# A change to a kernel

A Trainium2 kernel in raw Bass. Each change is traced through the code before it is run; then its result is given, and at the end why.

## The inputs

From the reference program:

~~~python
kernel_name = 'mk_vit_tower_cls_d4_tok_img768_r4_d547cc'
~~~

The reference program's inputs, by name, type and shape:

~~~text
x: float32 [8, 3, 128, 128]
cls_tok: float32 [1, 1, 192]
L0_tok_w_patch: float32 [768, 192]
L0_tok_b_patch: float32 [192]
L0_tok_g1: float32 [192]
L0_tok_beta1: float32 [192]
L0_tok_w_qkv: float32 [192, 2304]
L0_tok_w_out: float32 [768, 192]
L0_tok_b_out: float32 [192]
L0_tok_g2: float32 [192]
L0_tok_beta2: float32 [192]
L0_tok_w_ff1: float32 [192, 768]
L0_tok_b_ff1: float32 [768]
L0_tok_w_ff2: float32 [768, 192]
L0_tok_b_ff2: float32 [192]
L0_attn_Wq: float32 [192, 768]
L0_attn_Wk: float32 [192, 768]
L0_attn_Wv: float32 [192, 384]
L0_attn_Wg: float32 [192, 384]
L0_attn_Wo: float32 [384, 192]
L0_attn_gn_weight: float32 [384]
L0_attn_gn_bias: float32 [384]
L0_ffn_router_w: float32 [16, 192]
L0_ffn_w1: float32 [192, 3072]
L0_ffn_w2: float32 [3072, 192]
L1_attn_W_Q: float32 [12, 192, 64]
L1_attn_b_Q: float32 [12, 64]
L1_attn_W_K: float32 [12, 192, 64]
L1_attn_b_K: float32 [12, 64]
L1_attn_W_V: float32 [12, 192, 64]
L1_attn_b_V: float32 [12, 64]
L1_attn_W_O: float32 [12, 64, 192]
L1_attn_b_O: float32 [192]
L1_ffn_router_w: float32 [192, 8]
L1_ffn_w1: float32 [8, 192, 768]
L1_ffn_w2: float32 [8, 768, 192]
L2_attn_w_qkv: float32 [576, 192]
L2_attn_b_qkv: float32 [576]
L2_attn_w_proj: float32 [192, 192]
L2_attn_b_proj: float32 [192]
L2_ffn_fc1_w: float32 [768, 192]
L2_ffn_fc1_b: float32 [768]
L2_ffn_fc2_w: float32 [192, 768]
L2_ffn_fc2_b: float32 [192]
L2_ffn_gate_pair: float32 [6, 2, 192]
L2_ffn_atom_in_w: float32 [5, 768, 192]
L2_ffn_atom_in_b: float32 [5, 768]
L2_ffn_atom_out_w: float32 [5, 192, 768]
L2_ffn_atom_out_b: float32 [5, 192]
L2_ffn_balance_bias: float32 [6, 2]
L3_attn_w_q: float32 [8, 192, 96]
L3_attn_w_k: float32 [8, 192, 96]
L3_attn_w_v: float32 [8, 192, 96]
L3_attn_w_o: float32 [8, 96, 192]
L3_attn_rel_emb: float32 [8, 199, 96, 1]
L3_ffn_slots: float32 [64, 192]
L3_ffn_scale: float32 [64]
L3_ffn_fc1_weight: float32 [64, 192, 768]
L3_ffn_fc1_bias: float32 [64, 768]
L3_ffn_fc2_weight: float32 [64, 768, 192]
L3_ffn_fc2_bias: float32 [64, 192]
L3_ffn_norm_weight: float32 [192]
~~~

## The kernel

This version passes the check below. Parts that the changes do not touch are left out, as marked.

~~~python
from contextlib import ExitStack
import numpy as np
import concourse.bass as bass
from concourse import mybir
F32 = mybir.dt.float32
BF16 = mybir.dt.bfloat16
I32 = mybir.dt.int32
ALU = mybir.AluOpType
ACT = mybir.ActivationFunctionType
AX = mybir.AxisListType
B = 8
PATCHES = 64
T = PATCHES + 1
N = B * T
HALF = N // 2
D = 192
KC, KP = 2, 96
MLP = 768
HC = MLP // 128
SLOTS = 64
# ... lines 21 to 24 left out
ENTRY_TOK = 0
ENTRY_MOE0 = 1
ENTRY_MOE1 = ENTRY_MOE0 + 4
# ... lines 28 to 34 stand in the diff
    b_patch=2, cls=2, g1=2, beta1=2, g2=2, beta2=2, tok_b_out=2, tok_b_ff1=6, tok_b_ff2=2,
    gn_w=3, gn_b=3, router0=KC * E0, b_q=6, b_k=6, b_o=2, router1=KC * E1,
    b_qkv=9, b_proj=2, fc1_b=6, fc2_b=2, gate_pair=KC * 2 * NCLS, balance=2 * NCLS,
    atom_in_b=ATOMS * HC, atom_out_b=2 * KC * NCLS,
    norm_w=2, slots=D, slot_scale=1, slot_b1=SLOTS * HC, slot_b2=KC * SLOTS,
)
PACKS = dict(
    tok=dict(w_patch=6 * D, wq=KC * 768, wk=KC * 768, wv=KC * 768, wo=6 * D),
    ret=dict(wq=KC * 768, wk=KC * 768, wv=KC * 384, wg=KC * 384, wo=3 * D,
             cos_q=T, sin_q=T, cos_k=T, sin_k=T, mask=6 * T, perm=128),
    rope=dict(wq=KC * 768, wk=KC * 768, wv=KC * 768, wo=6 * D, b_v=768,
              cos=T, sin=T, causal=T, perm=128),
    quant=dict(w_qkv=9 * D, w_proj=KC * 384),
    rel=dict(wq=KC * 768, wk=KC * 768, wv=KC * 768, wo=8 * D, emb=12 * 96, flip=T),
)
def offsets(fields):
    at, out = 0, {}
# ... lines 52 to 55 left out
LAST = 99
class Signal:
    def __init__(self, sem):
        self.sem, self.base, self.total = sem, 0, 0
    def take(self, total):
        part = Signal(self.sem)
        part.base, part.total = self.base, total
        self.base += total
        return part
    def at(self, n):
        assert 1 <= n <= self.total, (n, self.total)
        return self.sem, self.base + n
class Order:
    def __init__(self, sem):
        self.sem, self.n = sem, 0
    def settle(self, eng, ins):
        self.n += 1
        ins.then_inc(self.sem, 1)
        eng.wait_ge(self.sem, self.n)
class Env:
# ... lines 76 to 81 stand in the diff
        ap = ap.unsqueeze(1)
    return ap.to_broadcast(list(shape))
def norm_stage(e, gamma=None, beta=None, center=True):
    h, xc, sq, xn, std = e.h, e.xc, e.sq, e.xn, e.std
    h_ready = e.h_ready
# ... lines 87 to 90 left out
    def tensor(pe):
        for r in h_ready:
# ... lines 93 to 120 left out
    def scalar(act):
        act.wait_ge(*xc_ready.at(1))
        act.activation(sq[:, :, :], xc[:, :, :], ACT.Square).then_inc(sq_ready.sem, 1)
        act.wait_ge(*var_ps.at(1))
        act.activation(halves(std[:, :]), e.ps[0:KP, 2:4, 0:HALF], ACT.Sqrt, bias=e.eps[0:KP, :],
                       scale=1.0 / D).then_inc(std_ready.sem, 1)
    e.add(tensor=tensor, vector=vector, scalar=scalar)
def project_stage(e, units, ready, pack=None):
# ... lines 129 to 135 left out
        for i, (rows, parts, _, _) in enumerate(units):
# ... lines 137 to 143 left out
    def scalar(act):
        for i in range(0, n, 2):
            rows, _, dst, bias = units[i]
            act.wait_ge(*ps_ready.at(i + 1))
            act.activation(halves(dst), e.ps[0:rows, 2 * (i % 4):2 * (i % 4) + 2, 0:HALF], ACT.Identity,
                           bias=0.0 if bias is None else bias).then_inc(by_act.sem, 1)
    def vector(dve):
        for i in range(1, n, 2):
            rows, _, dst, bias = units[i]
# ... lines 153 to 156 left out
            else:
                dve.tensor_scalar(halves(dst), src, bias, None, ALU.add).then_inc(by_dve.sem, 1)
    e.add(tensor=tensor, scalar=scalar, vector=vector)
def rotate_stage(e, units, perm, ready):
# ... lines 161 to 188 left out
    def scalar(act):
        for i in range(n):
# ... lines 191 to 194 left out
            bias = units[i][1]
            act.activation(halves(x[:, i % 2, :]), e.ps[:, 2 * (i % 2):2 * (i % 2) + 2, 0:HALF], ACT.Identity,
                           bias=0.0 if bias is None else bias).then_inc(x_sb.sem, 1)
# ... lines 198 to 218 left out
    e.add(tensor=tensor, scalar=scalar, gpsimd=gpsimd, vector=vector)
def attention_stage(e, kind, wv, ready, q_of, k_of, heads, dv, scale, t0=0, b_v=None, causal=None, bias=None,
# ... lines 221 to 251 left out
    def tensor(pe):
# ... lines 253 to 282 left out
        def outputs(b):
# ... lines 284 to 287 left out
            for i in range(hh):
                for par in range(2):
                    h = 2 * i + par
                    rows = slice(64 * par, 64 * par + 64) if paired else slice(0, dv)
# ... lines 292 to 302 left out
    def scalar(act):
        def values(b):
# ... lines 305 to 309 left out
            if b_v is None:
                act.activation(dst, src, ACT.Copy).then_inc(v_sb.sem, 1)
# ... lines 312 to 407 left out
    e.add(tensor=tensor, scalar=scalar, gpsimd=gpsimd, vector=vector)
def out_stage(e, parts, ready, bias=None):
# ... lines 410 to 427 left out
    e.add(tensor=tensor, vector=vector)
    e.h_ready = [added.at(1)]
def ffn_stage(e, first, entries, func, bias=None, out_bias=None, expert_of=None, ready=(), add=None):
    n = entries * HC
    up_ps, acted = e.sig["ffn_up"].take(n), e.sig["ffn_act"].take(n)
    gated = e.sig["ffn_gated"].take(n) if expert_of else None
    down, added = e.sig["ffn_down"].take(n), e.sig["h_ready"].take(1)
# ... lines 435 to 439 left out
    def tensor(pe):
# ... lines 441 to 443 left out
        def up(c):
            entry = first + c // HC
            if c % HC == 0:
                pe.wait_ge(e.up_loaded[entry % RING], 16 * (entry // RING + 1))
            if c >= 2:
                pe.wait_ge(*acted.at(c - 1))
            w = e.w_up[:, entry % RING, :].rearrange("p (k n) -> p k n", k=KC)
            for u in range(2):
                for k in range(KC):
                    last = pe.matmul(e.ps[:, 2 * (c % 2) + u, 0:HALF], w[:, k, 128 * (c % HC):128 * (c % HC) + 128],
                                     halves(e.xn[:, k, :])[:, u, :], start=(k == 0), stop=(k == KC - 1))
            last.then_inc(up_ps.sem, 1)
        def dn(c):
            entry = first + c // HC
            if c % HC == 0:
                pe.wait_ge(e.down_loaded[entry % RING], 16 * (entry // RING + 1))
            pe.wait_ge(*hidden_ready.at(c + 1))
            w = e.w_down[:, entry % RING, :].rearrange("p (c n) -> p c n", c=HC)
            for j in range(KC):
                for u in range(2):
                    last = pe.matmul(e.ps[0:KP, 4 + 2 * j + u, 0:HALF], w[:, c % HC, KP * j:KP * j + KP],
                                     halves(e.hid[:, c % 3, :])[:, u, :], start=(c == 0), stop=(c == n - 1))
            last.then_inc(down.sem, 1)
# ... lines 467 to 471 left out
    def scalar(act):
        for c in range(n):
            act.wait_ge(*up_ps.at(c + 1))
            if c >= 3:
                act.wait_ge(*down.at(c - 2))
            act.activation(halves(e.hid[:, c % 3, :]), e.ps[:, 2 * (c % 2):2 * (c % 2) + 2, 0:HALF], func,
                           bias=0.0 if bias is None else bias[:, c:c + 1]).then_inc(acted.sem, 1)
    def vector(dve):
        if expert_of:
            for c in range(n):
                dve.wait_ge(*acted.at(c + 1))
                dve.tensor_tensor(e.hid[:, c % 3, :], e.hid[:, c % 3, :], e.gates[:, expert_of(c), :], ALU.mult)\
                   .then_inc(gated.sem, 1)
        dve.wait_ge(*down.at(n))
# ... lines 486 to 494 left out
    e.add(tensor=tensor, scalar=scalar, vector=vector)
    e.h_ready = [added.at(1)]
# ... lines 497 to 548 left out
    e.add(tensor=tensor, scalar=scalar, vector=vector)
def build(nc, a, scratch, out):
    e = Env()
    e.scratch = scratch
    with ExitStack() as ctx:
        def sb(name, shape, dt=F32):
            return ctx.enter_context(nc.sbuf_tensor(name, shape, dt))
        def sem(name):
            return ctx.enter_context(nc.semaphore(name))
        res_at, res_n = offsets(RESIDENT)
        pack_at = {k: offsets(v) for k, v in PACKS.items()}
        res = sb("resident_sb", [128, res_n])
        pack_buf = [sb("pack_a", [128, max(pack_at[k][1] for k in ("tok", "rope", "rel"))]),
                    sb("pack_b", [128, max(pack_at[k][1] for k in ("ret", "quant"))])]
        def field(name, rows=128):
            at, n = res_at[name]
            return res[0:rows, at:at + n]
        def packed(stage, name, rows=128):
            at, n = pack_at[stage][0][name]
# ... lines 568 to 575 stand in the diff
        e.qT, e.kT, e.oT = big
        e.big = big
        work = sb("work", [128, 4680])
        e.work = work
        def part(at, rows, shape):
            n = 1
            for s in shape:
                n *= s
            names = " ".join(f"d{i}" for i in range(len(shape)))
            return work[0:rows, at:at + n].rearrange(f"p ({names}) -> p {names}",
                                                     **{f"d{i}": s for i, s in enumerate(shape)})
        e.part = part
        e.z = part(0, T, [2, 2, 390])
        e.pt = part(1560, T, [2, 2, 390])
        e.vb = part(3120, T, [2, 768])
# ... lines 591 to 595 left out
        e.mx, e.rs = sb("row_max", [T, 2, 6]), sb("row_sum", [T, 2, 2, 6])
        e.rt_p, e.rt_left = sb("rt_p", [T, B, E0]), sb("rt_left", [T, B, E0])
        e.rt_m8, e.rt_sum = sb("rt_m8", [T, B, 8]), sb("rt_sum", [T, B])
        e.eps = sb("eps", [128, 1])
        e.qs, e.qs2, e.qi = sb("q_scalars", [128, 64]), sb("q_scalars2", [128, 8]), sb("q_int", [128, 1], I32)[:, :]
        e.mx12, e.fi = sb("q_rows", [T, 2, 4, PADC]), sb("q_rows_int", [T, 4, PADC], I32)
        e.v16 = sb("q_values", [T, 768], BF16)
        e.emb_sum = sb("emb_sum", [86, 12])
        e.ps = ctx.enter_context(nc.psum_tensor("ps", [128, 8, 512], F32))
        names = """mean_ps xc_ready sq_ready var_ps std_ready xn_ready proj_ps proj_by_act proj_by_dve
            rot_ps rot_x rot_swapped rot_cosed rot_sined rot_turned
            att_v_ps att_v_sb att_s_ps att_s_read att_z att_p att_r att_pn att_pt_ps att_pt_sb att_o_ps att_o_sb
            att_fill out_ps h_ready ffn_up ffn_act ffn_gated ffn_down
            rt_ps rt_z rt_p rt_g rt_rep_ps rt_rep_sb""".split() + EXTRA_SIGNALS
        e.sig = {n: Signal(sem(n)) for n in names}
# ... lines 611 to 616 stand in the diff
        e.down_loaded = [sem(f"down_loaded{i}") for i in range(RING)]
        e.up_used, e.down_used = [], []
        progs = dict(tensor=[], vector=[], scalar=[], gpsimd=[], sync=[])
        def add(**k):
            for name, f in k.items():
                progs[name].append(f)
        e.add = add
        e.a = a
        e.nc = nc
        e.sem = sem
        e.sb = sb
        stages = ALL_STAGES[:LAST]
        def first_scalar(act):
            act.dma_start(pack_buf[1][:, 0:pack_at["ret"][1]], a["pack_ret"]).then_inc(e.pack_loaded[1], 16)
# ... lines 631 to 638 left out
        add(scalar=first_scalar, vector=first_vector, tensor=first_tensor, gpsimd=first_gpsimd)
        e.pack_uses = [1, 1]
        e.pack_buf, e.pack_at = pack_buf, pack_at
        e.h_ready = None
        for s in stages:
            s(e)
        h_ready = e.h_ready
        block = ctx.enter_context(nc.Block())
        @block.sync
        def _(sp):
# ... lines 649 to 655 stand in the diff
                if i >= RING:
                    sp.wait_ge(*e.down_used[i - RING])
                sp.dma_start(e.w_down[:, i % RING, :], a["ffn_down"][i]).then_inc(e.down_loaded[i % RING], 16)
            for f in progs["sync"]:
                f(sp)
            for r in h_ready:
                sp.wait_ge(*r)
            for slot in range(2):
                sp.wait_ge(e.pack_loaded[slot], 16 * e.pack_uses[slot])
            sp.dma_start(out, e.h[:, :, :]).then_inc(e.out_stored, 16)
            sp.wait_ge(e.out_stored, 16)
# ... lines 667 to 690 left out
    e.add(scalar=scalar)
def kc(ap, width):
    return lambda k, lo=0, hi=width: ap[:, k * width + lo:k * width + hi]
# ... lines 694 to 706 left out
    e.h_ready = e.projected
# ... lines 708 to 724 left out
    def add(dve, added):
        for j in range(KC):
            last = dve.scalar_tensor_tensor(
                out=halves(e.h[:, j, :]), in0=e.ps[0:KP, 4 + 2 * j:6 + 2 * j, 0:HALF],
                scalar=e.field("tok_b_ff2")[0:KP, j:j + 1], in1=halves(e.h[:, j, :]), op0=ALU.add, op1=ALU.add)
        e.dve_order.settle(dve, last)
        hv = e.h[:, :, :].rearrange("p k (b t) -> p k b t", t=T)
        dve.tensor_copy(hv[:, :, :, 0], e.field("cls", KP).unsqueeze(2).to_broadcast([KP, KC, B]))\
           .then_inc(added.sem, 1)
# ... lines 734 to 794 left out
    e.add(tensor=tensor, scalar=scalar, vector=vector)
# ... lines 796 to 829 left out
    ffn_stage(e, ENTRY_MOE1, E1, ACT.Gelu, expert_of=lambda c: c // HC, ready=[e.gated])
# ... lines 831 to 833 left out
def stage_quant(e):
# ... lines 835 to 838 left out
    at = [e.pack_at["quant"][1]]
    def ints(rows, n):
        lo = at[0]
# ... lines 842 to 858 left out
    s_att, negx0, x15, invx0, tmpi, half = col1(53), col1(54), col1(55), col1(56), col1(57), col1(58)
    pre, s_ctx, ratio_c = col1(59), col1(60), col1(61)
# ... lines 861 to 867 left out
    def w_vector(dve):
# ... lines 869 to 887 left out
        dve.tensor_copy(wpT, ps16(3)[:, 0:PADC * D]).then_inc(wT_sb.sem, 1)
# ... lines 889 to 906 left out
    e.add(vector=w_vector, tensor=w_tensor)
    norm_stage(e)
    x_ready = e.xn_ready
    def peak_gpsimd(i):
        def gpsimd(pool):
            pool.wait_ge(*peak.at(i))
            pool.partition_all_reduce(red, mx1, 128, bass.bass_isa.ReduceOp.max).then_inc(peaked.sem, 1)
        return gpsimd
    def x_vector(dve):
# ... lines 916 to 923 left out
        round16(dve, x_int.rearrange("p (k n) -> p k n", k=KC), e.xc[:, :, :]).then_inc(xint_ready.sem, 1)
# ... lines 925 to 928 left out
        dve.tensor_copy(half, s_x).then_inc(bint_ready.sem, 1)
    bint_ready = e.sig["q_bint"].take(1)
    e.add(vector=x_vector, gpsimd=peak_gpsimd(1))
# ... lines 932 to 961 left out
    e.add(vector=r_vector, gpsimd=peak_gpsimd(2))
# ... lines 963 to 1013 left out
    def scalar(act):
        act.wait_ge(*q16_ready.at(1))
        for b in range(B):
# ... lines 1017 to 1022 left out
            act.activation(r_, r_, ACT.Identity, bias=negx0[0:T, :], scale=0.5).then_inc(sg["v"].sem, 1)
# ... lines 1024 to 1079 left out
    e.add(tensor=tensor, scalar=scalar, gpsimd=gpsimd, vector=vector)
    c16_ready = e.sig["q_c16"].take(1)
    def c_vector(dve):
# ... lines 1083 to 1097 left out
        for j in range(KC):
            last = dve.tensor_scalar(halves(e.xc[:, j, :]), e.ps[0:KP, 2 * j:2 * j + 2, 0:HALF],
                                     bint_p[:, j:j + 1], out_s[:, j:j + 1], ALU.add, ALU.mult)
        dve_do(dve, last)
        dve.tensor_tensor(e.h[:, :, :], e.h[:, :, :], e.xc[:, :, :], ALU.add).then_inc(added.sem, 1)
    out_ps, added = e.sig["out_ps"].take(1), e.sig["h_ready"].take(1)
    def c_tensor(pe):
# ... lines 1105 to 1107 left out
                for c in range(PADC):
                    last = pe.matmul(e.ps[0:KP, 2 * j + u, 0:HALF], wpT[:, KP * (KC * c + j):KP * (KC * c + j) + KP],
                                     ctx16[:, c, u * HALF:(u + 1) * HALF], start=(c == 0), stop=(c == PADC - 1))
# ... lines 1111 to 1116 stand in the diff
    R = 2
    do = lambda dve, ins: e.dve_order.settle(dve, ins)
    cl = e.part(1600, KP, [KC, NCLS, B])
    prod = e.part(1700, KP, [KC, R, NCLS, B])
    c2 = e.part(1900, KP, [KC, NC_TOK])
    gw = e.field("gate_pair", KP).rearrange("p (k r n) -> p k r n", k=KC, r=R)
    gw2 = e.part(2000, KP, [KC, R * NCLS])
    lens = e.part(2030, 128, [NC_TOK + R * NCLS])
    lg = e.part(2100, 128, [R, NCLS, B])
    m = e.part(2200, 128, [NCLS, B])
    gate = e.part(2300, 128, [R, NCLS, B])
    H = [e.part(2400 + 288 * r, 128, [HC, NCLS, B]) for r in range(R)]
    pre = [e.part(3000 + 288 * i, 128, [HC, NCLS, B]) for i in range(2)]
    res = [e.part(3600 + 96 * r, KP, [KC, NCLS, B]) for r in range(R)]
# ... lines 1131 to 1136 left out
        for src, lo, n in ((prod.rearrange("p k r n b -> p k (r n b)"), 0, 96), (c2, 96, 48), (gw2, 144, 12)):
# ... lines 1138 to 1174 left out
    e.add(tensor=g_tensor, scalar=g_scalar, vector=g_vector)
# ... lines 1176 to 1184 left out
    up, pre_ready, acted = e.sig["a_up"].take(ATOMS), e.sig["a_pre"].take(ATOMS), e.sig["a_act"].take(ATOMS)
    down, added = e.sig["a_down"].take(ATOMS), e.sig["h_ready"].take(1)
# ... lines 1187 to 1190 left out
    def tensor(pe):
        for a in range(ATOMS):
            entry = ENTRY_ATOM + a
            pe.wait_ge(e.up_loaded[entry % RING], 16 * (entry // RING + 1))
# ... lines 1195 to 1201 left out
            last.then_inc(up.sem, 1)
        pe.wait_ge(*acted.at(ATOMS))
        for a in range(ATOMS):
            entry = ENTRY_ATOM + a
            pe.wait_ge(e.down_loaded[entry % RING], 16 * (entry // RING + 1))
# ... lines 1207 to 1213 left out
            last.then_inc(down.sem, 1)
    def scalar(act):
        for a in range(ATOMS):
            act.wait_ge(*pre_ready.at(a + 1))
            route = 0 if a < 3 else 1
            act.activation(H[route][:, :, classes(a), :], pre[a % 2][:, :, classes(a), :], ACT.Gelu)\
               .then_inc(acted.sem, 1)
    def vector(dve):
        bias = e.field("atom_in_b").rearrange("p (a c) -> p a c", a=ATOMS)
        for a in range(ATOMS):
            dve.wait_ge(*up.at(a + 1))
            if a >= 2:
                dve.wait_ge(*acted.at(a - 1))
# ... lines 1227 to 1230 left out
        dve.wait_ge(*down.at(ATOMS))
# ... lines 1232 to 1239 left out
    e.add(tensor=tensor, scalar=scalar, vector=vector)
    e.h_ready = [added.at(1)]
def stage_rel_attn(e):
# ... lines 1243 to 1246 left out
    bias = e.zf[0:T, :, 0:4 * T]
# ... lines 1248 to 1258 left out
    def b_scalar(act):
# ... lines 1260 to 1264 left out
        act.dma_start(hankel, bass.AP(e.scratch.tensor, 0, [[1, T], [W, 8], [1, T]])).then_inc(e.hankel_loaded, 16)
# ... lines 1266 to 1272 left out
    e.add(vector=b_vector, scalar=b_scalar, tensor=b_tensor)
# ... lines 1274 to 1278 left out
    attention_stage(e, "biased", lambda k, g: wv(k, 384 * g, 384 * g + 384), e.projected,
                    attn_qk(e.qT, 96), attn_qk(e.kT, 96), 8, 96, 96 ** -0.5, bias=bias)
    wo = e.packed("rel", "wo", 96).rearrange("p (h n) -> p h n", h=8)
    out_stage(e, [((lambda j, c=c: wo[:, c, KP * j:KP * j + KP]), (lambda u, c=c: halves(e.oT[0:96, c, :])[:, u, :]))
                  for c in range(8)], [e.attended])
def stage_slots(e):
    norm_stage(e)
# ... lines 1286 to 1292 stand in the diff
    dispT = e.big[1][0:T, 2, 0:S * B].rearrange("p (b s) -> p b s", b=B)
    combT = e.big[1][0:S, 3, :].rearrange("p (b t) -> p b t", b=B)
    xrow = e.big[1][0:T, 4:7, :].rearrange("p c n -> p (c n)")[:, 0:B * D]
    yrow = e.big[2][0:S, 0:3, :].rearrange("p c n -> p (c n)")[:, 0:B * D]
# ... lines 1297 to 1303 stand in the diff
    def ones_sum(pe, src, bank):
        for u in range(2):
            for k in range(KC):
# ... lines 1307 to 1309 left out
    def tensor(pe):
        pe.wait_ge(*s["slr"].at(1))
        for k in range(KC):
            last = pe.transpose(e.ps[0:KP, 7, k * S:k * S + S], sl[:, k * KP:(k + 1) * KP], e.ident[0:S, 0:S])
# ... lines 1314 to 1319 left out
        for b in range(B):
            for k in range(KC):
                last = pe.transpose(e.ps[0:T, 4 + b // 2, (b % 2) * D + k * KP:(b % 2) * D + k * KP + KP],
                                    xr[:, k, b * T:b * T + T], e.ident[0:KP, 0:KP])
        pe.wait_ge(*s["tok"].at(1))
        for u in range(2):
            for k in range(KC):
                pe.matmul(e.ps[0:S, u, 0:HALF], slT[:, k, :], halves(tok[:, k, :])[:, u, :],
                          start=(k == 0), stop=(k == KC - 1))
        for b in range(B):
            for k in range(KC):
                last = pe.matmul(e.ps[0:T, 2, b * S:b * S + S], tok[:, k, b * T:b * T + T], slT[:, k, :],
# ... lines 1332 to 1334 left out
        for b in range(B):
            pe.transpose(e.ps[0:T, 3, b * S:b * S + S], disp[:, b, :], e.ident[0:S, 0:S])
        for b in range(B):
# ... lines 1338 to 1346 stand in the diff
        act.wait_ge(*s["sl2"].at(1))
        act.activation(sn[:, 1:2], sn[:, 0:1], ACT.Sqrt).then_inc(s["sln"].sem, 1)
        act.wait_ge(*x_ready)
        act.activation(e.sq[:, :, :], e.xn[:, :, :], ACT.Square).then_inc(s["ms_sq"].sem, 1)
        act.wait_ge(*s["ms_ps"].at(1))
        act.activation(halves(e.std[:, :]), e.ps[0:KP, 0:2, 0:HALF], ACT.Sqrt, bias=e.eps[0:KP, :], scale=1.0 / D)\
# ... lines 1353 to 1360 left out
    def vector(dve):
# ... lines 1362 to 1382 left out
        dve.tensor_tensor(tok, xr, e.std[:, :].unsqueeze(1).to_broadcast([KP, KC, N]), ALU.mult).then_inc(s["tok"].sem, 1)
# ... lines 1384 to 1389 left out
        dve.tensor_tensor(disp.rearrange("p (u b) t -> p u b t", u=2), lgd,
                          md.rearrange("p (u b) -> p u b", u=2).unsqueeze(3).to_broadcast([S, 2, B // 2, T]),
                          ALU.subtract)
        dve.tensor_tensor(comb, lgc, mc.unsqueeze(2).to_broadcast([T, B, S]), ALU.subtract).then_inc(s["z"].sem, 1)
        dve.tensor_copy(xrow.rearrange("p (q n) -> p q n", q=4), e.ps[0:T, 4:8, 0:2 * D])
# ... lines 1395 to 1399 left out
        dve.tensor_tensor(disp, disp, sd.unsqueeze(2).to_broadcast([S, B, T]), ALU.mult)
        dve.tensor_tensor(comb, comb, sc.unsqueeze(2).to_broadcast([T, B, S]), ALU.mult).then_inc(s["w"].sem, 1)
        dve.wait_ge(*s["t_ps"].at(1))
# ... lines 1403 to 1508 stand in the diff
                                    y2[:, k, :, b], e.ident[0:KP, 0:KP])
        last.then_inc(turned.sem, 1)
        pe.wait_ge(*rows_sb.at(1))
        for j in range(KC):
            for b in range(B):
                last = pe.matmul(e.ps[0:KP, 4 + 2 * j + b // 4, (b % 4) * T:(b % 4) * T + T],
                                 yrow[:, b * D + j * KP:b * D + j * KP + KP], combT[:, b, :], start=True, stop=True)
        last.then_inc(out_ps.sem, 1)
    def o_vector(dve):
        dve.wait_ge(*turned.at(1))
        dve.tensor_copy(yrow.rearrange("p (q n) -> p q n", q=4), e.ps[0:S, 0:4, 0:2 * D]).then_inc(rows_sb.sem, 1)
        dve.wait_ge(*out_ps.at(1))
        for j in range(KC):
            last = dve.tensor_tensor(halves(e.h[:, j, :]), e.ps[0:KP, 4 + 2 * j:6 + 2 * j, 0:HALF],
                                     halves(e.h[:, j, :]), ALU.add)
# ... lines 1524 to 1537 stand in the diff
    at, n = offsets(fields)
    out = np.zeros((128, n), np.float32)
    for name, v in values.items():
        lo, width = at[name]
        v = v.reshape(v.shape[0], -1)
        assert v.shape[1] == width, (name, v.shape, width)
        out[0:v.shape[0], lo:lo + width] = v
    assert set(values) == set(fields), set(fields) ^ set(values)
    return out
def constant_tables():
    f = np.float32
    pos = np.arange(T, dtype=f)
    half = 64
    inv = f(1.0) / f(10000.0) ** (np.arange(half, dtype=f) / f(half))
# ... lines 1552 to 1574 left out
def host_layout(i):
    i = {k: np.asarray(v) for k, v in i.items()}
    c = constant_tables()
    def rows(w, p=KP):
# ... lines 1579 to 1593 left out
    a["resident"] = pack_fields(RESIDENT, dict(
        ones=np.ones((128, 128)), ident=np.eye(128), group_ones=c["group_ones"],
        b_patch=col(i["L0_tok_b_patch"], KP), cls=col(i["cls_tok"].reshape(-1), KP),
# ... lines 1597 to 1600 left out
        router0=rows(i["L0_ffn_router_w"].T), b_q=col(i["L1_attn_b_Q"][:, rope].reshape(-1), 128),
        b_k=col(i["L1_attn_b_K"][:, rope].reshape(-1), 128), b_o=col(i["L1_attn_b_O"], KP),
        router1=rows(i["L1_ffn_router_w"]), b_qkv=col(padded_b.reshape(-1), 128),
        b_proj=col(i["L2_attn_b_proj"], KP), fc1_b=col(i["L2_ffn_fc1_b"], 128), fc2_b=col(i["L2_ffn_fc2_b"], KP),
        gate_pair=i["L2_ffn_gate_pair"].reshape(NCLS, 2, KC, KP).transpose(3, 2, 1, 0),
        balance=np.broadcast_to(i["L2_ffn_balance_bias"].T.reshape(1, 2 * NCLS), (128, 2 * NCLS)),
# ... lines 1607 to 1613 stand in the diff
        w_patch=rows(i["L0_tok_w_patch"], 128), wq=rows(wqkv[:, 0:768]), wk=rows(wqkv[:, 768:1536]),
        wv=rows(wqkv[:, 1536:]), wo=rows(i["L0_tok_w_out"], 128)))
    a["pack_ret"] = pack_fields(PACKS["ret"], dict(
        wq=rows(i["L0_attn_Wq"]), wk=rows(i["L0_attn_Wk"]), wv=rows(i["L0_attn_Wv"]), wg=rows(i["L0_attn_Wg"]),
        wo=rows(i["L0_attn_Wo"], 128), cos_q=c["cos_q"], sin_q=c["sin_q"], cos_k=c["cos_k"], sin_k=c["sin_k"],
        mask=c["mask"], perm=c["swap64"]))
    a["pack_rope"] = pack_fields(PACKS["rope"], dict(
        wq=rows(heads(i["L1_attn_W_Q"][:, :, rope])), wk=rows(heads(i["L1_attn_W_K"][:, :, rope])),
        wv=rows(heads(i["L1_attn_W_V"])), wo=rows(i["L1_attn_W_O"].reshape(768, D), 128),
        b_v=np.broadcast_to(i["L1_attn_b_V"].reshape(1, 768), (T, 768)), cos=c["cos"], sin=c["sin"],
        causal=c["causal"], perm=c["swap32"]))
    a["pack_quant"] = pack_fields(PACKS["quant"], dict(
        w_qkv=rows(padded.reshape(9 * 128, D), 128), w_proj=rows(padded_p.reshape(D, 384))))
    a["pack_rel"] = pack_fields(PACKS["rel"], dict(
        wq=rows(heads(i["L3_attn_w_q"])), wk=rows(heads(i["L3_attn_w_k"])), wv=rows(heads(i["L3_attn_w_v"])),
        wo=i["L3_attn_w_o"].transpose(1, 0, 2), emb=emb, flip=np.eye(T)[::-1]))
    x = i["x"].reshape(B, 3, 8, 16, 8, 16).transpose(3, 5, 1, 0, 2, 4).reshape(768, B, PATCHES)
    full = np.zeros((768, B, T), np.float32)
# ... lines 1632 to 1642 stand in the diff
    from concourse.bass_utils import run_bass_kernel_spmd
    arrays = host_layout(inputs)
    nc = bacc.Bacc("TRN2", target_bir_lowering=False, num_devices=1)
# ... lines 1646 to 1651 left out
    return np.ascontiguousarray(got.transpose(2, 1, 0).reshape(B, T, D))
~~~

## The check

Each version is built for the chip and then run in the instruction-level simulator with its race detector on. The run must end, and the outputs must be finite and agree with the reference within bounds. A version can fail by a data race, a semaphore race, a deadlock, NaN or inf, wrong values, a read of memory that it has not written, or a refusal by the build. The simulator fills memory that was never written with NaN and refuses most reads of bytes that still belong to an earlier tile. The race detector takes semaphore waits and drains, with what follows from them, as order. Queue order serves between TensorE's matmuls and transposes, except in the row-tile case below; on another engine it does not order a compute instruction's write after an earlier compute instruction's read, whatever the distance. It also counts as data races, when nothing orders them, two engines on one PSUM bank and 32-partition quadrant, reads included; two matmuls from different row tiles of one tiling mode into one bank and quadrant; and two Pool instructions in which different Q7 cores both read or both write the same 16 partitions, the cores being counted from each operand's start partition. A wait on an engine's compute instruction covers its earlier compute instructions. Most reads of SBUF or PSUM bytes last written under another tensor's name are refused, padding included.

## Change 1, to the kernel above

~~~diff
--- before.py
+++ after.py
@@ -28,7 +28,8 @@
 ENTRY_FC = ENTRY_MOE1 + E1
 ENTRY_ATOM = ENTRY_FC + 1
 ENTRY_SLOT = ENTRY_ATOM + ATOMS
-ENTRIES = ENTRY_SLOT + SLOTS
+ENTRIES = ENTRY_SLOT
+UNIT = 3 * MLP
 RING = 4
 RESIDENT = dict(
     ones=128, ident=128, group_ones=128,
@@ -76,6 +77,8 @@
     pass
 def halves(ap):
     return ap.rearrange("p (u n) -> p u n", u=2)
+def strided(ap, offset, *dims):
+    return bass.AP(ap.tensor, ap.offset + offset, [list(ap.ap[0])] + [list(d) for d in dims])
 def over_images(table, shape):
     ap = table
     for _ in shape[1:-1]:
@@ -568,8 +571,12 @@
             return pack_buf[("tok", "ret", "rope", "quant", "rel").index(stage) % 2][0:rows, at:at + n]
         e.field, e.packed = field, packed
         e.ones, e.ident = field("ones"), field("ident")
-        e.w_up = sb("w_up", [KP, RING, KC * MLP])
+        w_up = sb("w_up", [128, RING, KC * MLP])
+        e.w_up = w_up[0:KP, :, :]
         e.w_down = sb("w_down", [128, RING, HC * D])
+        flat = [w_up[:, :, :].rearrange("p r n -> p (r n)"), e.w_down[:, :, :].rearrange("p r n -> p (r n)"),
+                pack_buf[1], pack_buf[0]]
+        e.slot_places = [f[:, UNIT * p:UNIT * p + UNIT] for f in flat for p in range(2)]
         e.h, e.xn, e.xc, e.sq = (sb(n, [KP, KC, N]) for n in ("h", "xn", "xc", "sq"))
         e.std = sb("std", [KP, N])
         big = [sb(n, [128, 8, N]) for n in ("q_or_gates", "k_or_gates", "o_or_patches")]
@@ -611,6 +618,7 @@
         e.dve_order, e.act_order, e.pool_order = Order(sem("dve_order")), Order(sem("act_order")), Order(sem("pool_order"))
         e.res_loaded, e.out_stored = sem("res_loaded"), sem("out_stored")
         e.x_loaded = sem("x_loaded")
+        e.slot_zeroed, e.slot_loaded = sem("slot_zeroed"), [sem(f"slot_loaded{n}") for n in range(8)]
         e.scratch_written, e.hankel_loaded = sem("scratch_written"), sem("hankel_loaded")
         e.pack_loaded = [sem("pack_a_loaded"), sem("pack_b_loaded")]
         e.up_loaded = [sem(f"up_loaded{i}") for i in range(RING)]
@@ -649,7 +657,7 @@
             sp.dma_start(res[:, :], a["resident"]).then_inc(e.res_loaded, 16)
             sp.dma_start(e.oT[:, 0:6, :], a["patches"]).then_inc(e.x_loaded, 16)
             sp.dma_start(pack_buf[0][:, 0:pack_at["tok"][1]], a["pack_tok"]).then_inc(e.pack_loaded[0], 16)
-            for i in range(min(len(e.up_used) + (RING if SLOT_STAGES else 0), ENTRIES)):
+            for i in range(len(e.up_used)):
                 if i >= RING:
                     sp.wait_ge(*e.up_used[i - RING])
                 sp.dma_start(e.w_up[:, i % RING, :], a["ffn_up"][i]).then_inc(e.up_loaded[i % RING], 16)
@@ -1111,6 +1119,7 @@
         last.then_inc(out_ps.sem, 1)
     e.add(vector=c_vector, gpsimd=peak_gpsimd(3), tensor=c_tensor)
     e.h_ready = [added.at(1)]
+    e.pack_b_free = e.h_ready
 def stage_routes(e):
     norm_stage(e)
     x_ready = e.xn_ready
@@ -1286,7 +1295,7 @@
     do = lambda dve, ins: e.dve_order.settle(dve, ins)
     S = SLOTS
     xr, tok = e.big[0][0:KP, 0:2, :], e.big[0][0:KP, 2:4, :]
-    yT = e.big[0][0:KP, 4:6, 0:S * B].rearrange("p k (s b) -> p k s b", b=B)
+    ytop, ybot = e.big[0][:, 4, 0:S * B], e.big[0][:, 5, 0:S * B // 2]
     y2 = e.big[0][0:KP, 6:8, 0:S * B].rearrange("p k (s b) -> p k s b", b=B)
     disp = e.big[1][0:S, 0, :].rearrange("p (b t) -> p b t", b=B)
     comb = e.big[1][0:T, 1, 0:S * B].rearrange("p (b s) -> p b s", b=B)
@@ -1297,7 +1306,6 @@
     sl, sl2, slT = e.part(0, S, [D]), e.part(192, S, [D]), e.part(384, KP, [KC, S])
     sn = e.part(520, S, [2])
     mb, sb_ = e.part(530, T, [2, B]), e.part(550, T, [2, B])
-    hb, hg = e.part(600, 128, [2, HC, B]), e.part(700, 128, [2, HC, B])
     names = "sl2 sln slr slt_ps slt_sb ms_sq ms_ps ms_std xr l_sq l_ps l_n tok lg_ps z p w t_ps t_sb y_ps y_sb".split()
     s = {n: e.sig["so_" + n].take(1) for n in names}
     x_ready = e.xn_ready
@@ -1338,9 +1346,9 @@
             last = pe.transpose(e.ps[0:S, b // 4, (b % 4) * T:(b % 4) * T + T], comb[:, b, :], e.ident[0:T, 0:T])
         last.then_inc(s["t_ps"].sem, 1)
         pe.wait_ge(*s["t_sb"].at(1))
-        for k in range(KC):
+        for lo, m in ((0, 128), (128, 64)):
             for b in range(B):
-                last = pe.matmul(e.ps[0:KP, 4 + k, b * S:b * S + S], xrow[:, b * D + k * KP:b * D + k * KP + KP],
+                last = pe.matmul(e.ps[0:m, 4 + lo // 128, b * S:b * S + S], xrow[:, b * D + lo:b * D + lo + m],
                                  dispT[:, b, :], start=True, stop=True)
         last.then_inc(s["y_ps"].sem, 1)
     def scalar(act):
@@ -1403,106 +1411,172 @@
         dve.tensor_copy(combT.rearrange("p (u b) t -> p u b t", u=2), e.ps[0:S, 0:2, 0:HALF].rearrange("p u (b t) -> p u b t", t=T))
         dve.tensor_copy(dispT, e.ps[0:T, 3, 0:S * B].rearrange("p (b s) -> p b s", b=B)).then_inc(s["t_sb"].sem, 1)
         dve.wait_ge(*s["y_ps"].at(1))
-        for k in range(KC):
-            last = dve.tensor_copy(yT[:, k], e.ps[0:KP, 4 + k, 0:S * B].rearrange("p (b s) -> p s b", b=B))
+        dve.tensor_copy(ytop.rearrange("p (s b) -> p s b", b=B), e.ps[:, 4, 0:S * B].rearrange("p (b s) -> p s b", b=B))
+        for half in range(2):
+            last = dve.tensor_copy(ybot[64 * half:64 * half + 64].rearrange("p (s b) -> p s b", b=B),
+                                   e.ps[0:64, 5, 0:S * B].rearrange("p (b s o) -> p o s b", b=B, o=2)[:, half])
         last.then_inc(s["y_sb"].sem, 1)
     e.add(tensor=tensor, scalar=scalar, vector=vector)
-    up, pre, acted = e.sig["sl_up"], e.sig["sl_pre"], e.sig["sl_act"]
-    down, out = e.sig["sl_down"], e.sig["sl_out"]
-    place = lambda u: (ENTRY_SLOT + u) % RING
-    loads = lambda u: (ENTRY_SLOT + u) // RING
-    GROUPS = SLOTS // RING
-    b1 = e.field("slot_b1").rearrange("p (s c) -> p s c", c=HC)
+    GS = 4
+    GR = GS * B
+    GROUPS = S // GS
+    sig = {n: e.sig["sl_" + n] for n in "stat up h turn1 pre act down y turn2 out".split()}
+    place = e.slot_places
+    b1 = e.field("slot_b1").rearrange("p (c s) -> p c s", c=HC)
     b2 = e.field("slot_b2", KP).rearrange("p (k s) -> p k s", k=KC)
-    def grouped(eng, body, last_body=None):
-        body(0)
-        with eng.Fori(1, GROUPS - 1) as i:
-            body(i)
-        (last_body or body)(GROUPS - 1)
-    def looped(i):
-        return not isinstance(i, int)
+    stat = e.part(600, 128, [2, 6, GR])
+    gel = e.part(1000, 128, [2, GS, HC, GR])
+    preb = e.part(2600, 128, [2, HC * GR])
+    hrow = e.part(3000, GR, [2, MLP])
+    yo = e.xc[0:GR, 0, 0:2 * D].rearrange("p (t n) -> p t n", t=2)
+    freed = list(e.h_ready)
+    def turns(eng, body):
+        body(0, False)
+        with eng.Fori(1, GROUPS // 2 - 1) as i:
+            body(i, False)
+        body(GROUPS // 2 - 1, True)
+    def since(eng, signal, n):
+        if not isinstance(n, int) or n > 0:
+            eng.wait_ge(signal.sem, n)
+    def slot_gpsimd(pool):
+        pool.memset(stat, 0.0)
+        pool.memset(gel, 0.0).then_inc(e.slot_zeroed, 1)
+        pool.wait_ge(e.slot_zeroed, 1)
+        pool.wait_ge(*s["y_sb"].at(1))
+        def body(i, final):
+            for v in range(2):
+                g = 2 * i + v
+                since(pool, sig["up"], 2 * g - 2)
+                f = stat[:, v].rearrange("p m r -> p (m r)")
+                pool.tensor_copy(strided(f, 0, [40, GS], [1, B]), ytop[:, bass.ds(g * GR, GR)].rearrange("p (u b) -> p u b", b=B))
+                for half in range(2):
+                    rows = slice(64 * half, 64 * half + 64)
+                    last = pool.tensor_copy(strided(f[rows], GS * GR + half * B, [48, 2], [1, B]),
+                                            ybot[rows, bass.ds(g * 2 * B, 2 * B)].rearrange("p (u b) -> p u b", b=B))
+                last.then_inc(sig["stat"].sem, 1)
+        turns(pool, body)
     def slot_tensor(pe):
-        pe.wait_ge(*s["y_sb"].at(1))
-        def do_up(i, u):
-            if looped(i) or RING * i + u >= 2:
-                pe.wait_ge(pre.sem, RING * i + u - 1)
-            p = place(u)
-            pe.wait_ge(e.up_loaded[p], 16 * (i + loads(u) + 1))
-            w = e.w_up[:, p, :].rearrange("p (k n) -> p k n", k=KC)
-            y = e.big[0][0:KP, 4:6, bass.ds((RING * i + u) * B, B)]
+        def up(i, v, p):
+            g = 2 * i + v
+            if p == 0:
+                pe.wait_ge(sig["stat"].sem, g + 1)
+                since(pe, sig["h"], g - 1)
+            pe.wait_ge(e.slot_loaded[4 * v + p], 16 * (i + 1))
+            w = place[4 * v + p].rearrange("p (m n) -> p m n", m=3)
+            for m, part in enumerate((2 * p, 2 * p + 1, GS + p)):
+                for n in range(2):
+                    last = pe.matmul(e.ps[0:GR, 2 * v + n, 0:384], stat[:, v, part, :], w[:, m, 384 * n:384 * n + 384],
+                                     start=(p == 0 and m == 0), stop=(p == 1 and m == 2))
+            last.then_inc(sig["up"].sem, 1)
+        def turn1(i, v):
+            g = 2 * i + v
+            pe.wait_ge(sig["h"].sem, g + 1)
+            since(pe, sig["pre"], g)
             for c in range(HC):
-                for k in range(KC):
-                    last = pe.matmul(e.ps[:, u % 2, B * c:B * c + B], w[:, k, 128 * c:128 * c + 128], y[:, k, :],
-                                     start=(k == 0), stop=(k == KC - 1))
-            last.then_inc(up.sem, 1)
-        def do_down(i, u):
-            p = place(u)
-            pe.wait_ge(e.down_loaded[p], 16 * (i + loads(u) + 1))
-            pe.wait_ge(acted.sem, RING * i + u + 1)
-            if looped(i) or RING * i + u >= 2:
-                pe.wait_ge(out.sem, RING * i + u - 1)
-            w = e.w_down[:, p, :].rearrange("p (c n) -> p c n", c=HC)
-            for j in range(KC):
-                for c in range(HC):
-                    last = pe.matmul(e.ps[0:KP, 2 + u % 2, B * j:B * j + B], w[:, c, KP * j:KP * j + KP],
-                                     hg[:, u % 2, c, :], start=(c == 0), stop=(c == HC - 1))
-            last.then_inc(down.sem, 1)
-        def body(i, final=False):
-            for u in range(RING):
-                if u + 1 < RING:
-                    do_up(i, u + 1)
-                elif not final:
-                    do_up(i + 1, 0)
-                do_down(i, u)
-        do_up(0, 0)
-        grouped(pe, body, lambda i: body(i, True))
+                last = pe.transpose(e.ps[:, 4, GR * c:GR * c + GR], hrow[:, v, 128 * c:128 * c + 128], e.ident[0:GR, 0:GR])
+            last.then_inc(sig["turn1"].sem, 1)
+        def dn(i, v):
+            g = 2 * i + v
+            pe.wait_ge(sig["act"].sem, g + 1)
+            since(pe, sig["y"], g - 1)
+            for p in range(2):
+                pe.wait_ge(e.slot_loaded[4 * v + 2 + p], 16 * (i + 1))
+                w = place[4 * v + 2 + p].rearrange("p (u c n) -> p u c n", u=2, c=HC)
+                for u in range(2):
+                    for c in range(HC):
+                        last = pe.matmul(e.ps[0:GR, 5 + v, 0:D], gel[:, v, 2 * p + u, c, :], w[:, u, c, :],
+                                         start=(p == 0 and u == 0 and c == 0), stop=(p == 1 and u == 1 and c == HC - 1))
+                last.then_inc(sig["down"].sem, 1)
+        def turn2(i, v):
+            g = 2 * i + v
+            pe.wait_ge(sig["y"].sem, g + 1)
+            since(pe, sig["out"], g)
+            for k in range(KC):
+                last = pe.transpose(e.ps[0:KP, 7, GR * k:GR * k + GR], yo[:, v, KP * k:KP * k + KP], e.ident[0:GR, 0:GR])
+            last.then_inc(sig["turn2"].sem, 1)
+        def body(i, final):
+            for v in range(2):
+                nxt = (i, 1) if v == 0 else (i + 1, 0)
+                more = v == 0 or not final
+                if more:
+                    up(*nxt, 0)
+                turn1(i, v)
+                if v == 1:
+                    turn2(i, 0)
+                elif not isinstance(i, int) or i != 0:
+                    turn2(i - 1, 1)
+                if more:
+                    up(*nxt, 1)
+                dn(i, v)
+        up(0, 0, 0)
+        up(0, 0, 1)
+        turns(pe, body)
+        turn2(GROUPS // 2 - 1, 1)
     def slot_scalar(act):
-        def body(i):
-            for u in range(RING):
-                act.wait_ge(pre.sem, RING * i + u + 1)
-                if looped(i) or RING * i + u >= 2:
-                    act.wait_ge(down.sem, RING * i + u - 1)
-                act.activation(hg[:, u % 2], hb[:, u % 2], ACT.Gelu).then_inc(acted.sem, 1)
-        grouped(act, body)
+        def body(i, final):
+            for v in range(2):
+                g = 2 * i + v
+                act.wait_ge(sig["up"].sem, 2 * g + 2)
+                since(act, sig["turn1"], g - 1)
+                act.activation(hrow[:, v].rearrange("p (n m) -> p n m", n=2), e.ps[0:GR, 2 * v:2 * v + 2, 0:384],
+                               ACT.Copy).then_inc(sig["h"].sem, 1)
+                act.wait_ge(sig["pre"].sem, g + 1)
+                since(act, sig["down"], 2 * g - 2)
+                out = strided(gel[:, v].rearrange("p u c r -> p (u c r)"), 0, [GR, HC], [HC * GR + B, GS], [1, B])
+                act.activation(out, preb[:, v].rearrange("p (c u b) -> p c u b", c=HC, u=GS), ACT.Gelu)\
+                   .then_inc(sig["act"].sem, 1)
+        act.wait_ge(e.slot_zeroed, 1)
+        turns(act, body)
     def slot_vector(dve):
-        def do_pre(i, u):
-            dve.wait_ge(up.sem, RING * i + u + 1)
-            if looped(i) or RING * i + u >= 2:
-                dve.wait_ge(acted.sem, RING * i + u - 1)
-            bias = b1[:, bass.ds(RING * i + u, 1), :].rearrange("p s c -> p (s c)").unsqueeze(2)
-            dve.tensor_tensor(hb[:, u % 2], e.ps[:, u % 2, 0:HC * B].rearrange("p (c b) -> p c b", b=B),
-                              bias.to_broadcast([128, HC, B]), ALU.add).then_inc(pre.sem, 1)
-        def do_out(i, u):
-            dve.wait_ge(down.sem, RING * i + u + 1)
-            bias = b2[:, :, bass.ds(RING * i + u, 1)]
-            dve.tensor_tensor(e.big[0][0:KP, 6:8, bass.ds((RING * i + u) * B, B)],
-                              e.ps[0:KP, 2 + u % 2, 0:KC * B].rearrange("p (k b) -> p k b", b=B),
-                              bias.to_broadcast([KP, KC, B]), ALU.add).then_inc(out.sem, 1)
-        def body(i, final=False):
-            for u in range(RING):
-                if u + 1 < RING:
-                    do_pre(i, u + 1)
-                elif not final:
-                    do_pre(i + 1, 0)
-                do_out(i, u)
-        do_pre(0, 0)
-        grouped(dve, body, lambda i: body(i, True))
+        def out(i, v):
+            g = 2 * i + v
+            dve.wait_ge(sig["turn2"].sem, g + 1)
+            bias = b2[:, :, bass.ds(g * GS, GS)].unsqueeze(3).to_broadcast([KP, KC, GS, B])
+            dve.tensor_tensor(e.big[0][0:KP, 6:8, bass.ds(g * GR, GR)].rearrange("p k (u b) -> p k u b", b=B),
+                              e.ps[0:KP, 7, 0:KC * GR].rearrange("p (k u b) -> p k u b", k=KC, b=B), bias, ALU.add)\
+               .then_inc(sig["out"].sem, 1)
+        def body(i, final):
+            for v in range(2):
+                g = 2 * i + v
+                dve.wait_ge(sig["turn1"].sem, g + 1)
+                since(dve, sig["act"], g - 1)
+                bias = b1[:, :, bass.ds(g * GS, GS)].unsqueeze(3).to_broadcast([128, HC, GS, B])
+                dve.tensor_tensor(preb[:, v].rearrange("p (c u b) -> p c u b", c=HC, u=GS),
+                                  e.ps[:, 4, 0:HC * GR].rearrange("p (c u b) -> p c u b", c=HC, u=GS), bias, ALU.add)\
+                   .then_inc(sig["pre"].sem, 1)
+                if v == 1:
+                    out(i, 0)
+                elif not isinstance(i, int) or i != 0:
+                    out(i - 1, 1)
+                dve.wait_ge(sig["down"].sem, 2 * g + 2)
+                since(dve, sig["turn2"], g - 1)
+                dve.tensor_copy(yo[:, v, :], e.ps[0:GR, 5 + v, 0:D]).then_inc(sig["y"].sem, 1)
+        turns(dve, body)
+        out(GROUPS // 2 - 1, 1)
     def slot_sync(sp):
-        def body(i):
-            for u in range(RING):
-                p = place(u)
-                sp.wait_ge(up.sem, RING * i + u + 1)
-                sp.dma_start(e.w_up[:, p, :], e.a["ffn_up"][ENTRY_SLOT + RING * (i + 1) + u]).then_inc(e.up_loaded[p], 16)
-                sp.wait_ge(down.sem, RING * i + u + 1)
-                sp.dma_start(e.w_down[:, p, :], e.a["ffn_down"][ENTRY_SLOT + RING * (i + 1) + u])\
-                  .then_inc(e.down_loaded[p], 16)
-        with sp.Fori(0, GROUPS - 1) as i:
-            body(i)
-    e.add(tensor=slot_tensor, scalar=slot_scalar, vector=slot_vector, sync=slot_sync)
+        for n in range(2 * GS):
+            if n == 0:
+                sp.wait_ge(*e.up_used[-1])
+            if n == 2:
+                sp.wait_ge(*e.down_used[-1])
+            if n == 4:
+                for r in e.pack_b_free:
+                    sp.wait_ge(*r)
+            if n == 6:
+                for r in freed:
+                    sp.wait_ge(*r)
+            sp.dma_start(place[n], e.a["slot_w"][n]).then_inc(e.slot_loaded[n], 16)
+        with sp.Fori(0, GROUPS // 2 - 1) as i:
+            for v in range(2):
+                for p in range(4):
+                    n = 4 * v + p
+                    sp.wait_ge(sig["up" if p < 2 else "down"].sem, 2 * (2 * i + v) + p % 2 + 1)
+                    sp.dma_start(place[n], e.a["slot_w"][8 * (i + 1) + n]).then_inc(e.slot_loaded[n], 16)
+    e.add(gpsimd=slot_gpsimd, tensor=slot_tensor, scalar=slot_scalar, vector=slot_vector, sync=slot_sync)
     turned, rows_sb = e.sig["so_yr_ps"].take(1), e.sig["so_yr_sb"].take(1)
     out_ps, added = e.sig["out_ps"].take(1), e.sig["h_ready"].take(1)
     def o_tensor(pe):
-        pe.wait_ge(out.sem, SLOTS)
+        pe.wait_ge(e.sig["sl_out"].sem, GROUPS)
         for b in range(B):
             for k in range(KC):
                 last = pe.transpose(e.ps[0:S, b // 2, (b % 2) * D + k * KP:(b % 2) * D + k * KP + KP],
@@ -1524,14 +1598,13 @@
         last.then_inc(added.sem, 1)
     e.add(tensor=o_tensor, vector=o_vector)
     e.h_ready = [added.at(1)]
-SLOT_STAGES = LAST >= 11
 EXTRA_SIGNALS = """gn_sums gn_ps gn_sq gn_silu gn_cent gn_std gn_done
     q_wint q_wt_ps q_wt_sb q_peak q_peaked q_xint q_bint q_q16 q_c16
     q_s_ps q_x q_f2 q_q q_pw q_r q_v q_e16 q_eT_ps q_eT_sb q_v_ps q_v_sb q_o_ps q_o_sb
     g_sq g_dots g_lens g_z g_p a_up a_pre a_act a_down rb_sum rb_flip rb_sb
     so_sl2 so_sln so_slr so_slt_ps so_slt_sb so_ms_sq so_ms_ps so_ms_std so_xr so_l_sq so_l_ps so_l_n so_tok
     so_lg_ps so_z so_p so_w so_t_ps so_t_sb so_y_ps so_y_sb so_yr_ps so_yr_sb
-    sl_up sl_pre sl_act sl_down sl_out""".split()
+    sl_stat sl_up sl_h sl_turn1 sl_pre sl_act sl_down sl_y sl_turn2 sl_out""".split()
 ALL_STAGES = [stage_embed, stage_tok_attn, stage_tok_ffn, stage_retention, stage_moe0, stage_rope_attn, stage_moe1,
               stage_quant, stage_routes, stage_rel_attn, stage_slots]
 def pack_fields(fields, values):
@@ -1607,7 +1680,7 @@
         atom_in_b=i["L2_ffn_atom_in_b"].reshape(ATOMS, HC, 128).transpose(2, 0, 1),
         atom_out_b=i["L2_ffn_atom_out_b"][dst].reshape(NCLS, 2, KC, KP).transpose(3, 1, 2, 0),
         norm_w=col(i["L3_ffn_norm_weight"], KP), slots=i["L3_ffn_slots"], slot_scale=i["L3_ffn_scale"][:, None],
-        slot_b1=i["L3_ffn_fc1_bias"].reshape(SLOTS, HC, 128).transpose(2, 0, 1),
+        slot_b1=i["L3_ffn_fc1_bias"].reshape(SLOTS, HC, 128).transpose(2, 1, 0),
         slot_b2=i["L3_ffn_fc2_bias"].reshape(SLOTS, KC, KP).transpose(2, 1, 0)))
     wqkv = i["L0_tok_w_qkv"]
     a["pack_tok"] = pack_fields(PACKS["tok"], dict(
@@ -1632,11 +1705,17 @@
     full[:, :, 1:] = x
     a["patches"] = np.ascontiguousarray(rows(full.reshape(768, N), 128))
     ups = [i["L0_tok_w_ff1"]] + [i["L0_ffn_w1"][:, 768 * n:768 * n + 768] for n in range(4)] + list(i["L1_ffn_w1"]) + \
-        [i["L2_ffn_fc1_w"].T] + [w.T for w in i["L2_ffn_atom_in_w"]] + list(i["L3_ffn_fc1_weight"])
+        [i["L2_ffn_fc1_w"].T] + [w.T for w in i["L2_ffn_atom_in_w"]]
     downs = [i["L0_tok_w_ff2"]] + [i["L0_ffn_w2"][768 * n:768 * n + 768] for n in range(4)] + list(i["L1_ffn_w2"]) + \
-        [i["L2_ffn_fc2_w"].T] + [w.T for w in i["L2_ffn_atom_out_w"]] + list(i["L3_ffn_fc2_weight"])
+        [i["L2_ffn_fc2_w"].T] + [w.T for w in i["L2_ffn_atom_out_w"]]
     a["ffn_up"] = np.stack([rows(w).reshape(KP, KC * MLP) for w in ups])
     a["ffn_down"] = np.stack([rows(w, 128).reshape(128, HC * D) for w in downs])
+    w1 = i["L3_ffn_fc1_weight"].reshape(SLOTS // 2, 2, D, MLP)
+    top = w1[:, :, 0:128].transpose(0, 2, 1, 3).reshape(SLOTS // 2, 128, 2 * MLP)
+    up = np.concatenate([top, w1[:, :, 128:].reshape(SLOTS // 2, 128, MLP)], axis=2)
+    down = i["L3_ffn_fc2_weight"].reshape(SLOTS // 2, 2, HC, 128, D).transpose(0, 3, 1, 2, 4)
+    a["slot_w"] = np.stack([up.reshape(-1, 2, 128, UNIT), down.reshape(-1, 2, 128, UNIT)], axis=1)\
+        .reshape(-1, 128, UNIT)
     return {k: np.ascontiguousarray(v) for k, v in a.items()}
 def kernel(**inputs):
     import concourse.bacc as bacc
~~~

### Trace

1. The hunks in order:
   - ENTRIES drops the slots; UNIT = 2304.
   - `strided` builds a bass.AP by hand.
   - w_up grows to 128 rows, and `slot_places` makes eight 2304-column windows over w_up, w_down, pack_buf[1] and pack_buf[0].
   - New semaphores `slot_zeroed` and `slot_loaded[0..7]`.
   - The SP preload loop runs over `len(e.up_used)` only.
   - `pack_b_free` is recorded after quant.
   - yT becomes ytop/ybot in big[0] planes 4 and 5, hb/hg go, and the y matmuls have M = 128 and 64 in banks 4 and 5.
   - The slot loop is rewritten in groups of four, with work columns 600 to 4536, e.xc, banks 0-5 and 6-7, and Pool as a new participant.
   - Signal names, the slot_b1 layout and the host array slot_w follow.

2. Windows. w_up is 4 × 1536 = 6144 columns, w_down 4 × 1152 = 4608, pack_a at least 6851 (rope), pack_b at least 5962 (ret). Each needs 2 × 2304 = 4608, and w_down meets that exactly. w_up gains rows, not bytes per partition, so space does not grow there.

3. Is a window overwritten too early by SP? n = 0 waits `e.up_used[-1]`, n = 2 `e.down_used[-1]`, n = 4 `e.pack_b_free` (quant is index 3, so buffer 1), and n = 6 `freed`, the h_ready of rel (index 4, buffer 0). The old loads are read by PE or earlier in those chains. In the Fori, i = 0, v = 0, p = 0 waits up >= 1, the first use of window 0; i = 6, v = 1, p = 3 waits down >= 2·13 + 2 = 28, the last use of window 7 in group 13. The DRAM index reaches 8·7 + 7 = 63 of 64. Closed.

4. Work columns. stat: 2·6·32 = 384 at 600 to 984. gel: 2·4·6·32 = 1536 at 1000 to 2536. preb: 384 at 2600 to 2984. hrow: 1536 at 3000 to 4536 of 4680. They are disjoint, and above the stage's own sl, sl2, slT, sn, mb and sb_, which end near 566. The same tensor also holds `e.z = part(0, T, [2, 2, 390])` at columns 0 to 1560 and `e.pt = part(1560, ...)` at 1560 to 3120, by name the attention stage's scores and transposed scores. stat and gel therefore lie over z and pt on partitions 0 to 64.

5. First Pool instructions of the new code:
   `pool.memset(stat, 0.0)`
   `pool.memset(gel, 0.0).then_inc(e.slot_zeroed, 1)`
   `pool.wait_ge(e.slot_zeroed, 1)`
   `pool.wait_ge(*s["y_sb"].at(1))`
   The y_sb wait stands after both memsets. Does anything earlier on Pool hold them until rel attention has finished with z and pt? Between attention and here, out_stage adds only `tensor=tensor, vector=vector`, norm_stage adds tensor, vector and scalar, and the first half of stage_slots adds tensor, scalar and vector. So the preceding Pool code is the gpsimd program of attention_stage for rel.

6. That program's body is left out. Could its last wait cover the last readers? Its consumers can be bounded. The Trainium skill's PSUM page says GpSimd cannot touch PSUM, so Pool cannot transpose z, evacuate the transposes into pt, or evacuate the outputs. Signal names give the chain att_pn, att_pt_ps, att_pt_sb, att_o_ps, att_o_sb; Pool's possible part, scaling or filling in SBUF, comes before att_pt_ps. For the last image (parity 1), z[1] occupies 780 to 1560 and pt[1] 2340 to 3120. PE's transposes still read z[1], and the output matmuls still read pt[1], after Pool's last contribution.
   stat covers 780 to 984 of z[1]; gel covers 1000 to 1560 of it and 2340 to 2536 of pt[1]. If Pool does nothing in this kind of attention, the memsets start earlier still, after `peak_gpsimd(3)` of quant, and land on the route parts such as `H` at 2400 and on parts of rel's z and pt. A trailing wait inside the hidden body that covered PE's last output would close this, but the earlier kernel had no Pool instruction after it that would need one.

7. The other side of the pair: do the consumers wait for the memsets? Act waits `e.slot_zeroed` only before the slot loop, and PE reaches stat only through sig["stat"]. PE's reads in attention wait for nothing from slot_zeroed. Neither direction is ordered, so a Pool write meets unordered PE reads of work, and the zeros can also damage attention.

8. Remaining Pool code. For g = 0, `ytop` is copied from partition 0 over 128 rows, then ybot on rows 0:64 and 64:128. Counted from the start partition, cores 0-3 serve rows 64:128 in the third copy, while cores 4-7 write them in the first. The check counts two Pool instructions whose different cores write the same 16 partitions, and no wait stands between the copies. The skill's GPSIMD page likewise says consecutive Pool instructions are no barrier between cores. This is a second data race of the same class, met later.

9. Zeros and strides. stat part u at flat 32u receives columns 8u: step 40 gives 0, 40, 80, 120. Parts 4 and 5 begin at 128 and 160; half 0 writes 128 and 176, half 1 writes 136 and 184, that is units 0 and 2 on the low rows, 1 and 3 on the high. The host's `w1[:, :, 128:]` reshaped to 128 rows agrees. gel: step 192 + 8 per unit gives block-diagonal columns. Values are sound.

10. Deadlock. For group g, PE runs up(g+1, 0), turn1(g), turn2(g-1), up(g+1, 1), dn(g); DVE runs pre(g), out(g-1), y(g); Act runs h(g), gelu(g). turn2(g-1) needs y >= g, made in DVE's previous turn, and out >= g-1, also earlier. At g = 0 `since` skips counts at or below 0. At g = 1, turn1 needs h >= 2 (up(1) was finished in turn 0) and pre >= 1. At g = 15 no further up runs; the final turn2 needs y >= 16 and out >= 15. No cycle.

11. PSUM. up uses banks 0-1 or 2-3 (v), rewritten after `since(pe, sig["h"], g - 1)`. Bank 4 is guarded by pre, 5 + v by y, 7 by out. `gel` is rewritten after down >= 2g-2, hrow after turn1 >= g-1, yo after turn2 >= g-1. Each counts the last reader. Matmuls write fp32 with at most 384 columns. Closed.

12. Ranking: the memsets placed before the y_sb wait come first in time, since Pool reaches them while attention's later readers are still to run. The core overlap in the Pool copies follows. The forecast is a data race, with damaged scores as its physical effect.

Verdict before the run: it fails with a data race (chance of passing: 4 in 100).

### Result

The version failed with a data race.

~~~text
RaceCondition: Single-core race (core 0)
WRITE(work) without proper synchronization with prior op WRITE(work) which is Pool instruction #84, but this WRITE is only synchronized with Pool instructions through #83.
Prior Instruction I-6926 :  PL TensorTensor wait:S[att_r]>=24 out=[dt.float32@work_set+780:[[4680, 65], [390, 2], [1, 260]]] in=[dt.float32@work_set+780:[[4680, 65], [390, 2], [1, 260]], dt.float32@row_sum_set+12:[[24, 65], [6, 2], [1, 4], [0, 65]]] op=AluOpType.mult  update:S[att_pn]++1
Current Instruction I-6927 :  PL Memset out=[dt.float32@work_set+600:[[4680, 128], [1, 384]]] mode=Const constant=0 
~~~

## Trying a fix

Steps 5 and 6 found the early memsets: I-6927 at work+600 (384 columns) meets attention's I-6926 at work+780, ordered only through Pool #83. Waiting `y_sb` first closes every earlier use. Step 8's core overlap needs counted waits inside each group and between groups.

~~~diff
--- before.py
+++ after.py
@@ -1440,19 +1440,22 @@
             eng.wait_ge(signal.sem, n)
     def slot_gpsimd(pool):
+        pool.wait_ge(*s["y_sb"].at(1))
         pool.memset(stat, 0.0)
         pool.memset(gel, 0.0).then_inc(e.slot_zeroed, 1)
         pool.wait_ge(e.slot_zeroed, 1)
-        pool.wait_ge(*s["y_sb"].at(1))
         def body(i, final):
             for v in range(2):
                 g = 2 * i + v
                 since(pool, sig["up"], 2 * g - 2)
+                since(pool, sig["stat"], 2 * g)
                 f = stat[:, v].rearrange("p m r -> p (m r)")
                 pool.tensor_copy(strided(f, 0, [40, GS], [1, B]), ytop[:, bass.ds(g * GR, GR)].rearrange("p (u b) -> p u b", b=B))
                 for half in range(2):
                     rows = slice(64 * half, 64 * half + 64)
-                    last = pool.tensor_copy(strided(f[rows], GS * GR + half * B, [48, 2], [1, B]),
-                                            ybot[rows, bass.ds(g * 2 * B, 2 * B)].rearrange("p (u b) -> p u b", b=B))
-                last.then_inc(sig["stat"].sem, 1)
+                    if half == 1:
+                        pool.wait_ge(sig["stat"].sem, 2 * g + 1)
+                    pool.tensor_copy(strided(f[rows], GS * GR + half * B, [48, 2], [1, B]),
+                                     ybot[rows, bass.ds(g * 2 * B, 2 * B)].rearrange("p (u b) -> p u b", b=B))\
+                        .then_inc(sig["stat"].sem, 1)
         turns(pool, body)
     def slot_tensor(pe):
@@ -1460,5 +1463,5 @@
             g = 2 * i + v
             if p == 0:
-                pe.wait_ge(sig["stat"].sem, g + 1)
+                pe.wait_ge(sig["stat"].sem, 2 * g + 2)
                 since(pe, sig["h"], g - 1)
             pe.wait_ge(e.slot_loaded[4 * v + p], 16 * (i + 1))
~~~

With `y_sb` waited first, the memsets follow attention and the dispatch. `stat` now counts two per group: the copy into rows 64:128 waits for 2g + 1, the next group's first copy for all earlier ones, PE for 2g + 2, ending at 32. Each later increment follows the counted ones, so no semaphore race arises. The remaining risk is a fault that the early stop hid in the slot loop, which has not yet run. Chance of passing: 77 in 100.

The patched version passed the check.

The run confirms the order: the memsets now follow `y_sb`, and the counted waits pass. It does not test the two repairs apart, and nothing was run on a chip. The patch cures the fault. It gives up any overlap of the memsets with the dispatch, where waiting for `freed` would likely do, and lets Pool's copies run less freely. That `y_sb` closes "every earlier use" rests partly on left-out lines.

## Why change 1 failed

The rule comes from the check's own text: queue order serves between TensorE's matmuls and transposes, except in the row-tile case, and semaphore waits and drains, with what follows from them, are taken as order, so this Pool write needs a wait or a drain that covers Pool's own earlier write to the same bytes. Before the change no printed Pool instruction after the attention program touched `work`, so its last writes there needed no such wait.

For the reported pair alone, both operands start at partition 0, so each Q7 core would rewrite its own partitions; that pair is likely harmless. PE's transposes of `z` come after `att_pn`, by the signal names (those lines are left out). Nothing held the memset for them, and `gel` also lies over `pt`. A chip would likely zero attention data (not run).

The trace in hindsight. Right cause. Steps 4 and 5 decided it: `stat` over `z`, and both memsets above the y_sb wait. Step 6 named PE's later reads as the victims, while the message names Pool's own earlier write; the misplaced memset is the same. Step 6 leaned on left-out lines and signal names; one doubt, whether Pool does any work in this kind of attention, is settled by I-6926, a multiply in `z[1]`, and the uncovered #84 shows that no trailing wait on Pool closes the pair. The recounted sizes (384, 1536, 384, 1536 columns) and counts (28, 63) hold. The second fault, step 8's Pool copies with different cores on rows 64 to 127, is absent from the patched version, which waits on `sig["stat"]` within and between groups; no message shows it.

To carry over. When a change gives an engine new work that writes SBUF scratch shared with an earlier stage, check that the first write to those bytes, a clear included, is ordered after that stage's last writer and last reader of them, the engine's own last write included. A wait that covers them gives that order; for the engine's own compute instructions a drain does too.
